# A change to a kernel

A Trainium2 kernel in raw Bass. Each change is traced through the code before it is run; then its result is given, and at the end why.

## The inputs

From the reference program:

~~~python
kernel_name = 'mk_recurrent_d4_jaxref_r8_c09f49'
~~~

The reference program's inputs, by name, type and shape:

~~~text
L0_attn_x: float32 [2, 1024, 128]
L0_attn_W_x: float32 [128, 96]
L0_attn_W_dt: float32 [64, 128]
L0_attn_b_dt: float32 [128]
L0_attn_A_log: float32 [128, 16]
L0_attn_D: float32 [128]
L0_attn_W_out: float32 [128, 128]
L0_attn_b_out: float32 [128]
L0_ffn_expert_tokens: float32 [8, 128]
L0_ffn_W1: float32 [8, 128, 512]
L0_ffn_b1: float32 [8, 512]
L0_ffn_W2: float32 [8, 512, 512]
L0_ffn_b2: float32 [8, 512]
L0_ffn_W3: float32 [8, 512, 128]
L0_ffn_b3: float32 [8, 128]
L1_attn_mask: bool [256, 256]
L1_attn_Wq: float32 [128, 128]
L1_attn_Wk: float32 [128, 128]
L1_attn_Wv: float32 [128, 128]
L1_attn_Wout: float32 [128, 128]
L1_ffn_gate_w: float32 [8, 128]
L1_ffn_w1: float32 [8, 128, 256]
L1_ffn_w2: float32 [8, 256, 128]
L1_ffn_w3: float32 [8, 128, 256]
L2_attn_Wq: float32 [128, 128]
L2_attn_bq: float32 [128]
L2_attn_Wv: float32 [128, 128]
L2_attn_bv: float32 [128]
L2_attn_anomaly_matrix: float32 [128, 128]
L2_ffn_router_w: float32 [16, 128]
L2_ffn_router_bias: float32 [16]
L2_ffn_up_proj: float32 [16, 128, 64]
L2_ffn_gate_proj: float32 [16, 128, 64]
L2_ffn_down_proj: float32 [16, 64, 128]
L2_ffn_sh_gate: float32 [128, 128]
L2_ffn_sh_up: float32 [128, 128]
L2_ffn_sh_down: float32 [128, 128]
L3_attn_time_maa_x: float32 [128]
L3_attn_time_maa_w: float32 [128]
L3_attn_time_maa_k: float32 [128]
L3_attn_time_maa_v: float32 [128]
L3_attn_time_maa_r: float32 [128]
L3_attn_time_maa_g: float32 [128]
L3_attn_time_maa_w1: float32 [128, 160]
L3_attn_time_maa_w2: float32 [5, 32, 128]
L3_attn_time_decay: float32 [128]
L3_attn_time_decay_w1: float32 [128, 64]
L3_attn_time_decay_w2: float32 [64, 128]
L3_attn_time_faaaa: float32 [2, 64]
L3_attn_Wr: float32 [128, 128]
L3_attn_Wk: float32 [128, 128]
L3_attn_Wv: float32 [128, 128]
L3_attn_Wg: float32 [128, 128]
L3_attn_Wo: float32 [128, 128]
L3_attn_ln_w: float32 [128]
L3_attn_ln_b: float32 [128]
L3_ffn_ln1_g: float32 [128]
L3_ffn_ln1_b: float32 [128]
L3_ffn_ln2_g: float32 [128]
L3_ffn_ln2_b: float32 [128]
L3_ffn_wq: float32 [128, 128]
L3_ffn_bq: float32 [128]
L3_ffn_wk: float32 [128, 128]
L3_ffn_bk: float32 [128]
L3_ffn_wv: float32 [128, 128]
L3_ffn_bv: float32 [128]
L3_ffn_wo: float32 [128, 128]
L3_ffn_bo: float32 [128]
L3_ffn_gate_w: float32 [128, 8]
L3_ffn_gate_b: float32 [8]
L3_ffn_w1: float32 [8, 128, 512]
L3_ffn_b1: float32 [8, 512]
L3_ffn_w2: float32 [8, 512, 128]
L3_ffn_b2: float32 [8, 128]
~~~

## The kernel

This version passes the check below. Parts that the changes do not touch are left out, as marked.

~~~python
from contextlib import ExitStack
import numpy as np
import concourse.bass as bass
from concourse import mybir
ALU = mybir.AluOpType
ACT = mybir.ActivationFunctionType
F32 = mybir.dt.float32
BF16 = mybir.dt.bfloat16
U32 = mybir.dt.uint32
I32 = mybir.dt.int32
AX = mybir.AxisListType
P = 128
BATCH, SEQ = 2, 1024
TOK = BATCH * SEQ
NT = TOK // P
CH = 512
NC = TOK // CH
# ... lines 18 to 21 left out
WC = 16
NWC = TOK // WC
class Layout:
    def __init__(self, parts):
        self.at, self.width = {}, 0
# ... lines 27 to 50 left out
        self.experts, self.sel, self.psum, self.scratch = experts, sel, psum, scratch
    def slot(self, i):
        return self.slots[:, i, :]
    def chunk(self, i, c):
        return self.slots[:, i, c * CH:(c + 1) * CH]
# ... lines 56 to 58 left out
    def c(self, name):
        a, p, n = CONSTS.at[name]
        return self.consts[0:p, a:a + n]
    def bank(self, b):
        return self.psum[:, b, :]
class Stage:
    def __init__(self, kit, name):
        self.kit, self.name, self.stack, self.sems = kit, name, ExitStack(), []
# ... lines 67 to 72 left out
    def block(self):
        return self.stack.enter_context(self.kit.nc.Block())
# ... lines 75 to 99 left out
        block = st.block()
        @block.sync
        def _(sp):
            sp.dma_start(kit.slot(x), x_dram).then_inc(x_loaded, 16)
            sp.dma_start(kit.small[:, :], small_dram).then_inc(arrivals.small, 16)
            sp.dma_start(flat_slots(kit, sel_slot, 3)[0:96, 0:40 * P], sel_dram).then_inc(arrivals.sel, 16)
            sp.wait_ge(x_loaded, 16)
        @block.scalar
        def _(act):
            act.dma_start(kit.consts[:, :], consts_dram).then_inc(consts_loaded, 16)
            act.wait_ge(consts_loaded, 16)
def await_small(kit, arrivals):
    with Stage(kit, "small") as st:
        block = st.block()
        @block.sync
        def _(sp):
            sp.wait_ge(arrivals.small, 16)
def cast_selectors(kit, arrivals, sel_slot):
    with Stage(kit, "sel") as st:
        block = st.block()
        @block.vector
        def _(dve):
            dve.wait_ge(arrivals.sel, 16)
            nc = kit.nc
            nc.vector.tensor_copy(kit.sel[:, :, :].rearrange("p a b -> p (a b)"), flat_slots(kit, sel_slot, 3)[0:96, 0:40 * P])
def start_experts(kit, name, sources, cols, landed):
    with Stage(kit, name) as st:
        block = st.block()
        @block.sync
        def _(sp):
            for r, source in enumerate(sources):
                sp.dma_start(kit.experts[:, r * cols:(r + 1) * cols], source).then_inc(landed[r], 16)
def layer_norm(kit, name, src, dst, square, stat, gamma=None, beta=None):
# ... lines 133 to 136 left out
        block = st.block()
        @block.tensor
        def _(pe):
            for c in range(NC):
                nc.tensor.matmul(kit.bank(c), kit.c("mean"), kit.chunk(src, c), start=True, stop=True).then_inc(mean_ready, 1)
            for c in range(NC):
                pe.wait_ge(squared, c + 1)
                nc.tensor.matmul(kit.bank(4 + c), kit.c("mean"), kit.chunk(square, c), start=True, stop=True).then_inc(var_ready, 1)
# ... lines 145 to 170 left out
def project(kit, name, jobs, fills=(), start=None):
# ... lines 172 to 174 left out
        block = st.block()
# ... lines 176 to 178 left out
        def _(sp):
            if start is not None:
                start(sp)
        @block.gpsimd
        def _(pool):
            for i, (memory, value) in enumerate(fills):
                if i >= 1:
                    pool.wait_ge(filled, i)
                nc.gpsimd.memset(memory, value).then_inc(filled, 1)
        @block.tensor
        def _(pe):
            for i, ((dst, w, src, bias, plus), c) in enumerate(steps):
                if i >= 8:
                    pe.wait_ge(by_act if i % 2 == 0 else by_dve, (i - 8) // 2 + 1)
                nc.tensor.matmul(kit.bank(i % 8), kit.w(w), kit.chunk(src, c), start=True, stop=True).then_inc(product, 1)
        @block.scalar
        def _(act):
            for i, ((dst, w, src, bias, plus), c) in enumerate(steps):
                if i % 2 == 0 and not by_dve_alone:
                    act.wait_ge(product, i + 1)
                    nc.scalar.activation(kit.chunk(dst, c), kit.bank(i % 8), ACT.Identity,
                                         bias=kit.w(bias) if bias else 0.0).then_inc(by_act, 1)
# ... lines 201 to 217 left out
        neg_abs, exped, logged, own, a_exp = map(st.sem, ("neg_abs", "exped", "logged", "own", "a_exp"))
        high_ready, rest_ready, middle_ready = map(st.sem, ("high", "rest", "middle"))
        block = st.block()
# ... lines 221 to 226 left out
        def _(pool):
            pool.wait_ge(arrivals.filled, 16)
            for j in range(NT):
                for k in range(TOP0):
                    nc.gpsimd.indirect_dma_start(slots_dram, bass.IndirectOffsetOnAxis(ap=places[:, k, j:j + 1], axis=0),
                                                 sorted_rows[:, k, j, :], None).then_inc(arrivals.scattered, 16)
# ... lines 233 to 301 left out
    index_f, first, second = field(528, 8), field(656, experts), field(912, experts)
# ... lines 303 to 313 left out
        logits, exp_in, exp_out, own = map(st.sem, ("logits", "exp_in", "exp_out", "own"))
        padded_ready, weights_ready, turned = map(st.sem, ("padded", "weights", "turned"))
        block = st.block()
        @block.gpsimd
        def _(pool):
            nc.gpsimd.memset(padded, 0.0).then_inc(padded_ready, 1)
# ... lines 320 to 399 left out
def sort_tokens(kit, name, src, gate, bias, top, block_rows, n_blocks, work, tokens, places, block_experts, weights=None):
# ... lines 401 to 412 left out
    any_e, upto, before, place, picked = (by_expert(a) for a in (768, 896, 1024, 1152, 1280))
# ... lines 414 to 422 left out
        logits, masks, own, ranks = map(st.sem, ("logits", "masks", "own", "ranks"))
        turned, copied, exp_in, exp_out = map(st.sem, ("turned", "copied", "exp_in", "exp_out"))
        block = st.block()
# ... lines 426 to 435 left out
            nc.tensor.matmul(kit.bank(1)[:, 0:N_E * NT], kit.c("earlier"), any_e.rearrange("p n j -> p (n j)"), start=True, stop=False)
# ... lines 437 to 516 left out
        block = st.block()
# ... lines 518 to 527 left out
        def _(act):
            for i in range(0, len(matrices), 2):
                act.wait_ge(spread_ready, i + 1)
                nc.scalar.activation(outs[i], kit.psum[:, 0:4, :].rearrange("p a b -> p (a b)"),
                                     ACT.Copy).then_inc(by_act, 1)
        @block.vector
        def _(dve):
            for i in range(1, len(matrices), 2):
                dve.wait_ge(spread_ready, i + 1)
                nc.vector.tensor_copy(outs[i], kit.psum[:, 4:8, :].rearrange("p a b -> p (a b)")).then_inc(by_dve, 1)
def merge(kit, name, x, s, tmp, g=None):
    nc = kit.nc
    with Stage(kit, name) as st:
        gated, own = map(st.sem, ("gated", "own"))
        block = st.block()
        @block.scalar
        def _(act):
            for c in range(NC):
                nc.scalar.activation(kit.chunk(tmp, c), kit.bank(4 + c) if g is None else kit.chunk(g, c), ACT.Silu).then_inc(gated, 1)
        @block.vector
        def _(dve):
            for c in range(NC):
                dve.wait_ge(gated, c + 1)
                nc.vector.tensor_tensor(kit.chunk(tmp, c), kit.chunk(tmp, c), kit.chunk(s, c), ALU.mult).then_inc(own, 1)
                dve.wait_ge(own, c + 1)
                nc.vector.tensor_tensor(kit.chunk(x, c), kit.chunk(x, c), kit.chunk(tmp, c), ALU.add)
HID = 512
HB = HID // P
# ... lines 556 to 563 left out
def experts_and_scan(kit, arrivals, dram, slots_dram, results_dram, block_experts, xn, h1, h2, delta, stacked, du, suffix, y,
                     decays_at, work_at, scan_at, small_at):
    nc = kit.nc
    n_blocks, n_steps = BLOCKS0, NSTATE * BATCH
# ... lines 568 to 578 left out
    x_block = [kit.slot(small_at)[:, a + r * ROWS0:a + (r + 1) * ROWS0] for r in range(2)]
    rows_out = [kit.scratch[:, CH + r * ROWS0:CH + (r + 1) * ROWS0] for r in range(2)]
# ... lines 581 to 586 left out
    with Stage(kit, "e0") as st:
        landed = [[st.sem(f"landed{n}{r}") for r in range(2)] for n in range(3)]
        rows_landed = [st.sem(f"rows_landed{r}") for r in range(X_RING)]
        hidden, gelu_done, x_turned, x_ready, expert_out, taken = map(st.sem, ("hidden", "gelu", "x_turned", "x_ready", "expert_out", "taken"))
        b_spread, c_spread, decay_ready, share_ready = map(st.sem, ("b", "c", "decay", "share"))
        b_used, scanned, shared, c_used, y_ready = map(st.sem, ("b_used", "scanned", "shared", "c_used", "y"))
        block = st.block()
# ... lines 594 to 599 left out
            def fetch_rows(b):
                if b >= X_RING:
                    sp.wait_ge(arrivals.returned[(b - X_RING) % 2], 32 * ((b - X_RING) // 2 + 1))
                sp.dma_start(rows_in[b % X_RING], slots_dram[b * ROWS0:(b + 1) * ROWS0].rearrange("(h p) n -> p h n", p=P)
                             ).then_inc(rows_landed[b % X_RING], 16)
# ... lines 605 to 627 left out
        def _(pe):
# ... lines 629 to 643 left out
                    last = nc.tensor.transpose(kit.bank(3)[:, h * P:(h + 1) * P], rows_in[b % X_RING][:, h, 0:P], kit.c("ident"))
# ... lines 645 to 669 left out
            def spread_step(k):
                for banks, row, free, done in ((4, k // 2, b_used, b_spread), (6, NSTATE + k // 2, c_used, c_spread)):
                    if k >= 1:
                        pe.wait_ge(free, k)
                    for c in range(2):
                        at = k % 2 * SEQ + c * CH
# ... lines 676 to 726 left out
        def _(dve):
            def scan_step(k):
                at = k % 2 * SEQ
# ... lines 730 to 745 left out
            def take_rows(b):
                dve.wait_ge(x_turned, b + 1)
                nc.vector.tensor_copy(x_block[b % 2], kit.bank(3)[:, 0:ROWS0]).then_inc(x_ready, 1)
            def take_result(b):
# ... lines 750 to 752 left out
                bias = ring[2][b % 2][:, HB * P:HB * P + P].unsqueeze(1).broadcast_to([P, 2, P])
# ... lines 754 to 766 left out
        def _(pool):
            def add_step(k):
                at = k % 2 * SEQ
# ... lines 770 to 773 left out
            def give_back(b):
# ... lines 775 to 784 left out
def combine(kit, name, results_dram, top, scale, func, rows_at, dst, weights=None):
    nc = kit.nc
    rows = flat_slots(kit, rows_at, top).rearrange("p (k j n) -> p k j n", k=top, n=P)
    per = NT // NC
# ... lines 789 to 791 left out
        block = st.block()
# ... lines 793 to 803 left out
        def _(sp):
            for c in range(NC):
                for k in range(top):
                    from_rows = results_dram[k * TOK + c * CH:k * TOK + (c + 1) * CH].rearrange("(j p) n -> p j n", p=P)
                    sp.dma_start(rows[:, k, c * per:(c + 1) * per, :], from_rows).then_inc(loaded[c], 16)
# ... lines 809 to 817 left out
                        last = nc.tensor.matmul(kit.bank(c)[:, j * P:(j + 1) * P], rows[:, k, c * per + j, :], kit.c("ident"),
                                                start=k == 0, stop=k == top - 1)
                last.then_inc(summed, 1)
        @block.scalar
        def _(act):
            for c in range(NC):
                act.wait_ge(summed, c + 1)
                nc.scalar.activation(kit.chunk(dst, c), kit.bank(c), func, scale=scale)
# ... lines 826 to 829 left out
        block = st.block()
        @block.vector
        def _(dve):
            for c in range(NC):
                nc.vector.tensor_tensor(kit.chunk(s, c), kit.chunk(s, c), kit.chunk(g, c), ALU.mult).then_inc(gated, 1)
            for c in range(NC):
                dve.wait_ge(gated, c + 1)
                nc.vector.tensor_tensor(kit.chunk(x, c), kit.chunk(x, c), kit.chunk(s, c), ALU.add)
PARTS = 3
GROUP = 64
TERMS = ((0, 3), (1, 2), (2, 1))
PAIR_ROWS = DH * 6
# ... lines 842 to 848 left out
def attention(kit, name, placed, scatter, xn, weights, out, q_stack, k_stack, sums, values, work):
# ... lines 850 to 861 left out
        block = st.block()
        @block.tensor
        def _(pe):
            for j in range(NT):
                nc.tensor.matmul(kit.bank(j // 4)[:, (j % 4) * P:(j % 4 + 1) * P], kit.slot(xn)[:, j * P:(j + 1) * P],
                                 kit.w(wv), start=True, stop=True).then_inc(tile_ready, 1)
# ... lines 868 to 889 left out
    PAIR_TILES = 2 * KT
# ... lines 891 to 901 left out
    with Stage(kit, name) as st:
        stacked = [st.sem(f"stacked{r}") for r in range(STACKS)]
        scores_a, maxed, max_split, max_turned = map(st.sem, ("scores_a", "maxed", "max_split", "max_turned"))
        scores_b, exped, summed, evacuated, own = map(st.sem, ("scores_b", "exped", "summed", "evacuated", "own"))
        stored, inverted = [st.sem("stored0"), st.sem("stored1")], st.sem("inverted")
        block = st.block()
# ... lines 908 to 911 left out
        def tile(n):
            p, at = divmod(n, PAIR_TILES)
            return p, at % 2, at // 2
        def weigh(pe, g, part):
            p, _, t = tile(2 * g)
            b, h = pairs[p]
            at = part * (CH // 2)
# ... lines 919 to 968 left out
        def _(pool):
            if scatter is not None:
                scatter.begin(pool)
            for p in range(n_pairs):
# ... lines 973 to 984 left out
                for a in range(2):
                    pool.wait_ge(max_turned, 2 * p + a + 1)
                    at = GROUP * a + PAIR_ROWS
# ... lines 988 to 1021 left out
        def _(sp):
            def stack(p):
# ... lines 1024 to 1026 left out
                for a in range(2):
                    h, at = h0 + a, GROUP * a
# ... lines 1029 to 1035 left out
            def store(p):
                b, h0 = pairs[p]
                sp.wait_ge(evacuated, p + 1)
                for j in range(4):
                    a, c = divmod(j, 2)
                    h, row = h0 + a, 32 * j + 16 * a
                    for dst, r in ((kit.slot(out), row), (den, row + DH)):
                        at = b * SEQ + c * CH
# ... lines 1044 to 1069 left out
        block = st.block()
# ... lines 1071 to 1092 left out
        def _(act):
            for i, (m, c) in enumerate(steps):
                act.wait_ge(product, i + 1)
                if i >= 4:
                    act.wait_ge(gated, i - 2)
                nc.scalar.activation(kit.chunk(gates, i % 4), kit.bank(2 * (i % 2)), ACT.Silu).then_inc(silu_done, 1)
# ... lines 1099 to 1114 left out
        squared, sum_ready, norm_ready, diag_ready, bcast_ready, own = map(st.sem, ("squared", "sum", "norm", "diag", "bcast", "own"))
        block = st.block()
# ... lines 1117 to 1127 left out
        def _(act):
            for c in range(NC):
                nc.scalar.activation(kit.chunk(square, c), kit.chunk(xn, c), ACT.Square).then_inc(squared, 1)
            act.wait_ge(sum_ready, 1)
            nc.scalar.activation(norm, kit.psum[:, 4, 0:NT], ACT.Sqrt).then_inc(norm_ready, 1)
# ... lines 1133 to 1139 left out
            nc.vector.tensor_tensor(diag, kit.c("ident").unsqueeze(1).broadcast_to([P, NT, P]), spread(inv, P),
                                    ALU.mult).then_inc(diag_ready, 1)
# ... lines 1142 to 1153 left out
        block = st.block()
        @block.tensor
        def _(pe):
            for j in range(NT):
                nc.tensor.matmul(kit.bank(j // 4)[:, (j % 4) * P:(j % 4 + 1) * P], kit.slot(scaled)[:, j * P:(j + 1) * P],
                                 kit.w("v2"), start=True, stop=True).then_inc(v_ready, 1)
        @block.vector
        def _(dve):
            for g in range(4):
                dve.wait_ge(v_ready, 4 * g + 4)
                nc.vector.tensor_tensor(v[:, 4 * g:4 * g + 4, :], kit.bank(g).rearrange("p (j n) -> p j n", n=P),
                                        kit.w("bv2").unsqueeze(1).broadcast_to([P, 4, P]), ALU.add)
    with Stage(kit, name) as st:
        scores, maxed, bias_ready, exped, p_turned = map(st.sem, ("scores", "maxed", "bias", "exped", "p_turned"))
        pt_copied, ctx_ready, ctx_scaled, ctx_turned, copied, own = map(st.sem, ("pt", "ctx", "ctx_scaled", "ctx_turned", "copied", "own"))
        block = st.block()
# ... lines 1170 to 1203 left out
                    nc.tensor.transpose(kit.bank(7)[:, 0:P], res[:, t, :], kit.c("ident")).then_inc(ctx_turned, 1)
# ... lines 1205 to 1240 left out
def wkv_inputs(kit, name, way, xn, xx, r, kk, v_in, g, w, v, mix, t0, t1):
    nc = kit.nc
    with Stage(kit, name + "_mix") as st:
        own, mix_ready, tanh_ready = map(st.sem, ("own", "mix", "tanh"))
        m_ready, m_used = st.sem("m"), st.sem("m_used")
        block = st.block()
        targets = (w, kk, v_in, r, g)
        @block.gpsimd
        def _(pool):
            way.begin(pool)
            for j in range(NT):
                way.tile(j)
        @block.vector
        def _(dve):
# ... lines 1255 to 1260 left out
            for n in range(5 * NC):
                s, c = n // NC, n % NC
                dve.wait_ge(m_ready, n + 1)
                nc.vector.scalar_tensor_tensor(kit.chunk(targets[s], c), kit.bank(4 + n % 4), kit.w("maa")[:, s:s + 1], kit.chunk(xx, c),
                                               ALU.add, ALU.mult).then_inc(m_used, 1)
# ... lines 1266 to 1285 left out
        def _(act):
            for n in range(2 * NC):
                m, c = (P if n < NC else 32), n % NC
                act.wait_ge(mix_ready, n + 1)
                nc.scalar.activation(kit.chunk(mix + n // NC, c)[0:m], kit.bank(c)[0:m], ACT.Tanh).then_inc(tanh_ready, 1)
    with Stage(kit, name + "_decay") as st:
        low, tanh_done, full, exp_done = map(st.sem, ("low", "tanh", "full", "exp"))
        block = st.block()
        @block.tensor
        def _(pe):
            for c in range(NC):
                nc.tensor.matmul(kit.bank(c)[0:64], kit.w("decay_w1"), kit.chunk(w, c), start=True, stop=True).then_inc(low, 1)
            for c in range(NC):
                pe.wait_ge(tanh_done, c + 1)
                nc.tensor.matmul(kit.bank(4 + c), kit.w("decay_w2"), kit.chunk(t1, c)[0:64], start=True, stop=True).then_inc(full, 1)
        @block.scalar
        def _(act):
            for c in range(NC):
                act.wait_ge(low, c + 1)
                nc.scalar.activation(kit.chunk(t1, c)[0:64], kit.bank(c)[0:64], ACT.Tanh).then_inc(tanh_done, 1)
            for c in range(NC):
                act.wait_ge(full, c + 1)
                nc.scalar.activation(kit.chunk(w, c), kit.bank(4 + c), ACT.Exp, bias=kit.w("decay")).then_inc(exp_done, 1)
                act.wait_ge(exp_done, 2 * c + 1)
# ... lines 1310 to 1316 stand in the diff
    R, K, V, W_, RD, T0, T1 = map(by_chunk, (r, kk, v, w, rd, t0, t1))
    ring = [T0, T1, by_chunk(head_decay), by_chunk(tail_decay)]
    PER = NWC // NC
    with Stage(kit, name + "_near") as st:
        pair, spread_ready, used, own = map(st.sem, ("pair", "spread", "used", "own"))
        added = st.sem("added")
        block = st.block()
        @block.vector
        def _(dve):
# ... lines 1326 to 1330 left out
            def produce(d):
# ... lines 1332 to 1342 left out
                nc.vector.tensor_tensor(T[:, :, d:], RD[:, :, d:], K[:, :, 0:WC - d], ALU.mult).then_inc(pair, 1)
# ... lines 1344 to 1360 left out
                    last = nc.tensor.matmul(total, kit.c("ident"), T[:, c * PER:(c + 1) * PER, d:], start=d == 0, stop=d == WC - 1)
# ... lines 1362 to 1377 left out
    ke = kit.slot(key_even).rearrange("p (j n) -> p j n", n=P)
    ko = kit.slot(key_odd).rearrange("p (j n) -> p j n", n=P)
    vt = kit.slot(v_tok).rearrange("p (j n) -> p j n", n=P)
    whole = kit.scratch[:, 0:NWC]
    with Stage(kit, name + "_far") as st:
        own, turned, near_taken, v_ready, keys_ready = map(st.sem, ("own", "turned", "near_taken", "v", "keys"))
        block = st.block()
        @block.vector
        def _(dve):
# ... lines 1387 to 1401 left out
            then(nc.vector.tensor_tensor_scan(kit.slot(tail_decay)[:, ::-1], kit.slot(t0)[:, ::-1], kit.slot(t1)[:, ::-1],
                                              0.0, ALU.mult, ALU.add))
            nc.vector.tensor_tensor(kit.slot(kk), kit.slot(kk), kit.slot(tail_decay), ALU.mult).then_inc(keys_ready, 1)
            for g in range(4):
                dve.wait_ge(turned, 4 * g + 4)
                bank = kit.bank(g).rearrange("p (j n) -> p j n", n=P)
                nc.vector.tensor_scalar(ke[:, 4 * g:4 * g + 4, :], bank, kit.c("even"), None, ALU.mult)
                nc.vector.tensor_scalar(ko[:, 4 * g:4 * g + 4, :], bank, kit.c("odd"), None, ALU.mult)
        @block.tensor
        def _(pe):
            for j in range(NT):
                nc.tensor.matmul(kit.bank(4 + j // 4)[:, (j % 4) * P:(j % 4 + 1) * P], kit.slot(v_in)[:, j * P:(j + 1) * P],
# ... lines 1414 to 1416 left out
            for j in range(NT):
                nc.tensor.transpose(kit.bank(j // 4)[:, (j % 4) * P:(j % 4 + 1) * P], kit.slot(kk)[:, j * P:(j + 1) * P],
                                    kit.c("ident")).then_inc(turned, 1)
        @block.scalar
        def _(act):
            for c in range(NC):
                nc.scalar.activation(kit.chunk(y, c), kit.bank(c), ACT.Copy).then_inc(near_taken, 1)
# ... lines 1424 to 1450 stand in the diff
                    row = 64 * (g % 2) + 32 * (n // 2)
                    keys = (ke, ko)[n % 2]
                    for h in range(2):
                        head = slice(64 * h, 64 * h + 64)
# ... lines 1455 to 1487 stand in the diff
        mean_ready, centered, squared, var_ready, std_ready, own = map(st.sem, ("mean", "centered", "squared", "var", "std", "own"))
        silu_done = st.sem("silu")
        block = st.block()
        @block.tensor
        def _(pe):
            for c in range(NC):
# ... lines 1494 to 1498 left out
        def _(act):
# ... lines 1500 to 1502 left out
            for c in range(NC):
                act.wait_ge(var_ready, c + 1)
                nc.scalar.activation(kit.chunk(stat, c), kit.bank(4 + c), ACT.Sqrt, bias=kit.c("eps_wkv")).then_inc(std_ready, 1)
# ... lines 1506 to 1523 left out
ROWS3 = 256
BLOCKS3 = (TOK + 8 * (ROWS3 - 1)) // ROWS3
E3_PIECES = (HID, HB, HB * P, P)
E3_COLS = sum(E3_PIECES)
E3_RING = 3
E3_ROWS = 6
E3_AHEAD = 4
class Sorted:
    def __init__(self, kit, top, dram, cols, slots_dram, results_dram, tokens, places, block_experts, rows_at, filled, coded, scattered, landed,
                 rows_landed, returned):
        self.kit, self.top, self.dram, self.cols, self.slots_dram, self.results_dram = kit, top, dram, cols, slots_dram, results_dram
# ... lines 1535 to 1544 left out
    def weights(self, b):
        r = b % E3_RING
        return self.kit.experts[:, r * self.cols:(r + 1) * self.cols]
    def rows(self, b):
        r = b % E3_ROWS
        return self.kit.slot(self.rows_at)[:, r * 2 * TAGGED:(r + 1) * 2 * TAGGED].rearrange("p (h n) -> p h n", n=TAGGED)
    def await_weights(self, engine, b):
        engine.wait_ge(self.landed[b % E3_RING], 16 * (b // E3_RING + 1))
    def await_rows(self, engine, b):
        engine.wait_ge(self.rows_landed[b % E3_ROWS], 16 * (b // E3_ROWS + 1))
    def fetch_weights(self, sp, b):
        e = sp.value_load(self.block_experts[:, b:b + 1], min_val=0, max_val=7)
        sp.dma_start(self.weights(b), self.dram[bass.ds(e, 1)].rearrange("a p n -> p (a n)")).then_inc(self.landed[b % E3_RING], 16)
    def fetch_rows(self, sp, b):
        sp.dma_start(self.rows(b), self.slots_dram[b * ROWS3:(b + 1) * ROWS3].rearrange("(h p) n -> p h n", p=P)
                     ).then_inc(self.rows_landed[b % E3_ROWS], 16)
    def start(self, sp):
        for b in range(E3_RING):
            self.fetch_weights(sp, b)
        sp.wait_ge(self.scattered, 16 * NT * self.top)
        for b in range(E3_AHEAD):
            self.fetch_rows(sp, b)
    def give_back(self, b, rows):
        for h in range(2):
# ... lines 1569 to 1670 stand in the diff
    gates, hidden_sb = ([kit.slot(work_at)[:, (a + r) * CH:(a + r + 1) * CH].rearrange("p (m t) -> p m t", t=ROWS3) for r in range(2)] for a in (0, 2))
    x_block, rows_out = ([kit.slot(blocks_at)[:, (a + r) * ROWS3:(a + r + 1) * ROWS3] for r in range(2)] for a in (0, 2))
    with Stage(kit, name) as st:
        x_turned, x_ready, gate_ready, up_ready, silu_done, gated = map(st.sem, ("x_turned", "x_ready", "gate", "up", "silu", "gated"))
        expert_out, taken = st.sem("out"), st.sem("taken")
        block = st.block()
        @block.sync
        def _(sp):
            for i in range(n_blocks):
                b = i + E3_AHEAD
                if b < n_blocks:
                    if b >= E3_ROWS:
                        sp.wait_ge(way.returned[(b - E3_ROWS) % 2], 32 * ((b - E3_ROWS) // 2 + 1))
                    way.fetch_rows(sp, b)
                b = i + E3_RING
                if b < n_blocks:
                    sp.wait_ge(expert_out, i + 1)
                    way.fetch_weights(sp, b)
            for r in range(2):
                sp.wait_ge(way.returned[r], 32 * ((n_blocks - 1 - r) // 2 + 1))
        @block.tensor
        def _(pe):
            def turn_rows(b):
                way.await_rows(pe, b)
                if b >= 2:
                    pe.wait_ge(x_ready, b - 1)
                for h in range(2):
                    last = nc.tensor.transpose(kit.bank(6 + b % 2)[:, h * P:(h + 1) * P], way.rows(b)[:, h, 0:P], kit.c("ident"))
                last.then_inc(x_turned, 1)
            def first(b):
                w = way.weights(b)
                way.await_weights(pe, b)
                pe.wait_ge(x_ready, b + 1)
                for m in range(M):
                    if b >= 1:
                        pe.wait_ge(gated, M * (b - 1) + m + 1)
                    nc.tensor.matmul(kit.bank(m)[:, 0:ROWS3], w[:, m * P:(m + 1) * P], x_block[b % 2], start=True, stop=True).then_inc(gate_ready, 1)
                    nc.tensor.matmul(kit.bank(2 + m)[:, 0:ROWS3], w[:, E1_HID + m * P:E1_HID + (m + 1) * P], x_block[b % 2],
                                     start=True, stop=True).then_inc(up_ready, 1)
            def second(b):
                w = way.weights(b)
                pe.wait_ge(gated, M * (b + 1))
                if b >= 2:
                    pe.wait_ge(taken, b - 1)
# ... lines 1715 to 1737 left out
        def _(dve):
# ... lines 1739 to 1745 left out
            def take_rows(b):
                dve.wait_ge(x_turned, b + 1)
                if b >= 2:
                    dve.wait_ge(up_ready, M * (b - 1))
                nc.vector.tensor_copy(x_block[b % 2], kit.bank(6 + b % 2)[:, 0:ROWS3]).then_inc(x_ready, 1)
            def take_result(b):
                dve.wait_ge(expert_out, b + 1)
                if b >= 2:
                    dve.wait_ge(way.returned[b % 2], 32 * (b // 2))
                nc.vector.tensor_copy(rows_out[b % 2], kit.bank(4 + b % 2)[:, 0:ROWS3]).then_inc(taken, 1)
# ... lines 1756 to 1765 left out
        def _(pool):
            for b in range(n_blocks):
                pool.wait_ge(taken, b + 1)
                way.give_back(b, rows_out[b % 2])
def finish(kit, name, results_dram, rows_at, residual, s, x, tmp, out_dram, stored):
    nc = kit.nc
    rows = kit.slot(rows_at).rearrange("p (j n) -> p j n", n=P)
    per = NT // NC
# ... lines 1774 to 1776 left out
        block = st.block()
# ... lines 1778 to 1791 left out
                    last = nc.tensor.transpose(kit.bank(c)[:, j * P:(j + 1) * P], rows[:, c * per + j, :], kit.c("ident"))
                last.then_inc(turned, 1)
        @block.scalar
        def _(act):
            for c in range(NC):
                act.wait_ge(summed, c + 1)
                nc.scalar.activation(kit.chunk(tmp, c), kit.chunk(tmp, c), ACT.Silu).then_inc(gated, 1)
# ... lines 1799 to 1816 left out
        block = st.block()
# ... lines 1818 to 1826 left out
        block = st.block()
        @block.sync
        def _(sp):
            sp.dma_start(tokens.rearrange("p k j n -> p (k j) n")[:, :, P:P + 1].bitcast(U32),
                         codes_dram.unsqueeze(2), allow_slow_non_contiguous=True).then_inc(coded, 16)
def await_rows(kit, arrivals):
    with Stage(kit, "coded") as st:
        block = st.block()
        @block.sync
        def _(sp):
            sp.wait_ge(arrivals.coded, 16)
def layer0(kit, dram, fill_dram, codes_dram, fill3_dram, slots1_dram, slots3_dram, arrivals):
    nc = kit.nc
    slots_dram = nc.dram_tensor("slots0", (BLOCKS0 * ROWS0, TAGGED), F32, kind="Internal").ap()
    results_dram = nc.dram_tensor("results0", (TOP0 * TOK + BLOCKS0 * ROWS0, P), F32, kind="Internal").ap()
# ... lines 1842 to 1850 left out
    scan_inputs(kit, arrivals, tokens, places, slots_dram, XN, low=9, delta=10, suffix=11, rows=15, stacked=14, rest=16, du=13, y=12)
    experts_and_scan(kit, arrivals, dram, slots_dram, results_dram, block_experts, XN, h1=15, h2=16, delta=10, stacked=14, du=13,
                     suffix=11, y=12, decays_at=7, work_at=17, scan_at=3, small_at=2)
# ... lines 1854 to 1856 left out
def layer1(kit, dram, codes_dram, slots_dram, arrivals):
    nc = kit.nc
    results_dram = nc.dram_tensor("results1", (TOP0 * TOK + BLOCKS0 * ROWS0, P), F32, kind="Internal").ap()
    tokens = flat_slots(kit, 15, 3)[:, 0:TOP0 * NT * TAGGED].rearrange("p (k j n) -> p k j n", k=TOP0, n=TAGGED)
    places = kit.scratch[:, 512:512 + TOP0 * NT].bitcast(U32).rearrange("p (k j) -> p k j", k=TOP0)
    weights = kit.scratch[:, 544:544 + TOP0 * NT].rearrange("p (k j) -> p k j", k=TOP0)
    block_experts = kit.scratch[0:1, 576:576 + BLOCKS0].bitcast(I32)
    way = Sorted(kit, TOP0, dram, E1_COLS, slots_dram, results_dram, tokens, places, block_experts, 5, arrivals.filled1, arrivals.coded1,
# ... lines 1865 to 1867 left out
    sort_tokens(kit, "r1", XN, "gate1", None, TOP0, ROWS3, BLOCKS0, work=3, tokens=tokens, places=places, block_experts=block_experts,
                weights=weights)
# ... lines 1870 to 1884 left out
def layer3(kit, dram, codes_dram, slots_dram, arrivals, out_dram, stored):
    nc = kit.nc
    results_dram = nc.dram_tensor("results3", (TOK + BLOCKS3 * ROWS3, P), F32, kind="Internal").ap()
    at = E3_RING * E3_COLS
    tokens = kit.experts[:, at:at + NT * TAGGED].rearrange("p (k j n) -> p k j n", k=1, n=TAGGED)
    places = kit.scratch[:, 512:512 + NT].bitcast(U32).rearrange("p (k j) -> p k j", k=1)
    block_experts = kit.scratch[0:1, 576:576 + BLOCKS3].bitcast(I32)
    way = Sorted(kit, 1, dram, E3_COLS, slots_dram, results_dram, tokens, places, block_experts, 1, arrivals.filled3, arrivals.coded3,
                 arrivals.scattered3, arrivals.experts[3], arrivals.rows3, arrivals.returned3)
    layer_norm(kit, "n3", X, XN, 3, 4)
    layer_norm(kit, "f1", XN, 3, 4, 5, "ln1_g", "ln1_b")
    attention(kit, "a3", arrivals.placed[1], None, 3, ("q3", "k3", "v3", "bq3", "bk3"), 3, q_stack=4, k_stack=7, sums=10, values=12, work=14)
    start_codes(kit, "c3", arrivals.coded3, tokens, codes_dram[:, 0:NT])
    add_bias(kit, "bv", 3, "bv3")
    project(kit, "fo", [(17, "o3", 3, "bo3", XN)])
    layer_norm(kit, "f2", 17, 3, 6, 7, "ln2_g", "ln2_b")
# ... lines 1901 to 1910 stand in the diff
    with Stage(kit, name) as st:
        block = st.block()
        @block.vector
        def _(dve):
            nc.vector.tensor_scalar(kit.slot(slot), kit.slot(slot), kit.w(bias), None, ALU.add)
def allocate(nc, ctx):
    def sb(name, shape, dt=F32):
        return ctx.enter_context(nc.sbuf_tensor(name, shape, dt))
    return Kit(nc, sb("slots", [P, SLOTS, TOK]), sb("small_sb", [P, SMALL.width]), sb("consts_sb", [P, CONSTS.width]),
               sb("experts", [P, EXPERT_COLS]), sb("sel_sb", [96, 40, P], BF16),
               ctx.enter_context(nc.psum_tensor("psum", [P, 8, CH], F32)), sb("scratch", [P, 1024]))
EXPERT_COLS = 2 * E0_COLS
def recurrent_layers(nc, x, small, consts, sel, fill0, codes0, fill3, experts0, experts1, experts2, experts3, out):
    with ExitStack() as ctx:
        kit = allocate(nc, ctx)
# ... lines 1926 to 1928 left out
        slots3 = nc.dram_tensor("slots3", (BLOCKS3 * ROWS3, TAGGED), F32, kind="Internal").ap()
# ... lines 1930 to 1978 left out
    one = np.ones((128, 128), np.float32)
# ... lines 1980 to 1984 left out
        "earlier": (p[:, None] < p[None, :]), "first_tile": np.tile(np.arange(128) % NT != 0, (128, 1)),
# ... lines 1986 to 2002 left out
    rows = np.zeros((n, TAGGED), np.uint32)
# ... lines 2004 to 2037 left out
~~~

## The check

Each version is built for the chip and then run in the instruction-level simulator with its race detector on. The run must end, and the outputs must be finite and agree with the reference within bounds. A version can fail by a data race, a semaphore race, a deadlock, NaN or inf, wrong values, a read of memory that it has not written, or a refusal by the build. The simulator fills memory that was never written with NaN and refuses most reads of bytes that still belong to an earlier tile.

## Change 1, to the kernel above

~~~diff
--- before.py
+++ after.py
@@ -1310,7 +1310,7 @@
                 nc.scalar.activation(kit.chunk(w, c), kit.chunk(w, c), ACT.Exp, scale=-1.0).then_inc(exp_done, 1)
     project(kit, name + "_rkvg", [(r, "Wr", r, None, None), (kk, "Wk", kk, None, None), (v, "Wv", v_in, None, None),
                                   (g, "Wg", g, None, None)], start=way.start)
-def wkv(kit, name, r, kk, v_in, v, w, y, rd, t0, t1, head_decay, tail_decay, key_even, key_odd, v_tok, states):
+def wkv(kit, name, r, kk, v_in, v, w, y, rd, t0, t1, head_decay, tail_decay, key_even, key_odd, v_tok):
     nc = kit.nc
     def by_chunk(slot):
         return kit.slot(slot).rearrange("p (n t) -> p n t", t=WC)
@@ -1424,27 +1424,54 @@
             for g in range(4):
                 act.wait_ge(v_ready, 4 * g + 4)
                 nc.scalar.activation(vt[:, 4 * g:4 * g + 4, :], kit.bank(4 + g).rearrange("p (j n) -> p j n", n=P), ACT.Copy)
+def wkv_state_and_experts(kit, name, way, rd, y, key_even, key_odd, v_tok, states, hidden_at, blocks_at):
+    nc = kit.nc
+    ke, ko, vt = (kit.slot(i).rearrange("p (j n) -> p j n", n=P) for i in (key_even, key_odd, v_tok))
+    whole = kit.scratch[:, 0:NWC]
     state = flat_slots(kit, states, 4).rearrange("p (n i) -> p n i", i=WKV_HEAD)
+    PER = NWC // NC
     GROUP = 4
     GROUPS = NWC // GROUP
-    with Stage(kit, name + "_state") as st:
-        kv_ready, state_ready, first_state, state_own, y_ready = map(st.sem, ("kv", "state", "first", "state_own", "y"))
+    n_blocks = BLOCKS3
+    hidden_sb = [kit.slot(hidden_at)[:, r * SEQ:(r + 1) * SEQ].rearrange("p (m t) -> p m t", t=ROWS3) for r in range(2)]
+    x_block, rows_out = ([kit.slot(blocks_at)[:, (a + r) * ROWS3:(a + r + 1) * ROWS3] for r in range(2)] for a in (0, 2))
+    w1_at, b1_at, w2_at, b2_at = (sum(E3_PIECES[:n]) for n in range(4))
+    with Stage(kit, name) as st:
+        kv_ready, state_ready, first_state, state_own, y_ready, y_taken = map(st.sem, ("kv", "state", "first", "state_own", "y", "y_taken"))
+        x_turned, x_ready, hidden, relu_done, expert_out, taken = map(st.sem, ("x_turned", "x_ready", "hidden", "relu", "out", "taken"))
         block = st.block()
         def kv(g, n):
-            return kit.bank(2 * (g % 2) + n // 2)[:, 64 * (n % 2):64 * (n % 2) + 64]
+            return kit.bank(g % 2)[:, 64 * n:64 * n + 64]
+        @block.sync
+        def _(sp):
+            for i in range(n_blocks):
+                b = i + E3_AHEAD
+                if b < n_blocks:
+                    if b >= E3_ROWS:
+                        sp.wait_ge(way.returned[(b - E3_ROWS) % 2], 32 * ((b - E3_ROWS) // 2 + 1))
+                    way.fetch_rows(sp, b)
+                b = i + E3_RING
+                if b < n_blocks:
+                    sp.wait_ge(taken, i + 1)
+                    way.fetch_weights(sp, b)
+            for r in range(2):
+                sp.wait_ge(way.returned[r], 32 * ((n_blocks - 1 - r) // 2 + 1))
         @block.tensor
         def _(pe):
             def read(g):
                 pe.wait_ge(state_ready, g + 1)
+                c = g * GROUP // PER
+                if g * GROUP % PER == 0 and c >= 2:
+                    pe.wait_ge(y_taken, c - 1)
                 for n in range(GROUP):
-                    c = g * GROUP + n
-                    at = c % PER * WC
+                    t = g * GROUP + n
+                    at = t % PER * WC
                     for h in range(2):
                         rows = slice(64 * h, 64 * h + 64)
-                        last = nc.tensor.matmul(kit.bank(4 + c // PER)[rows, at:at + WC], state[rows, c, :],
-                                                kit.slot(rd)[rows, c * WC:(c + 1) * WC], start=True, stop=True)
+                        last = nc.tensor.matmul(kit.bank(2 + c % 2)[rows, at:at + WC], state[rows, t, :],
+                                                kit.slot(rd)[rows, t * WC:(t + 1) * WC], start=True, stop=True)
                 last.then_inc(y_ready, 1)
-            for g in range(GROUPS):
+            def write(g):
                 if g >= 2:
                     pe.wait_ge(state_ready, g - 1)
                 for n in range(GROUP):
@@ -1455,33 +1482,115 @@
                         last = nc.tensor.matmul(kv(g, n)[head], keys[row:row + 32, g // 2, head], vt[row:row + 32, g // 2, head],
                                                 start=True, stop=True)
                 last.then_inc(kv_ready, 1)
-                if g >= 2:
-                    read(g - 2)
+            def turn_rows(b):
+                way.await_rows(pe, b)
+                if b >= 1:
+                    pe.wait_ge(x_ready, b)
+                for h in range(2):
+                    last = nc.tensor.transpose(kit.bank(7)[:, h * P:(h + 1) * P], way.rows(b)[:, h, 0:P], kit.c("ident"))
+                last.then_inc(x_turned, 1)
+            def first(b, m):
+                w = way.weights(b)
+                if m == 0:
+                    way.await_weights(pe, b)
+                    pe.wait_ge(x_ready, b + 1)
+                if HB * b + m >= 2:
+                    pe.wait_ge(relu_done, HB * b + m - 1)
+                nc.tensor.matmul(kit.bank(4 + m % 2)[:, 0:ROWS3], w[:, w1_at + m * P:w1_at + (m + 1) * P], x_block[b % 2],
+                                 start=True, stop=True).then_inc(hidden, 1)
+            def second(b):
+                w = way.weights(b)
+                pe.wait_ge(relu_done, HB * (b + 1))
+                if b >= 1:
+                    pe.wait_ge(taken, b)
+                for h in range(2):
+                    for k in range(HB):
+                        last = nc.tensor.matmul(kit.bank(6)[:, h * P:(h + 1) * P], hidden_sb[b % 2][:, k, h * P:(h + 1) * P],
+                                                w[:, w2_at + k * P:w2_at + (k + 1) * P], start=k == 0, stop=k == HB - 1)
+                last.then_inc(expert_out, 1)
+            turn_rows(0)
+            for i in range(GROUPS // 2):
+                write(2 * i)
+                if i < n_blocks:
+                    first(i, 0)
+                    first(i, 1)
+                if i >= 1:
+                    read(2 * i - 2)
+                if i + 1 < n_blocks:
+                    turn_rows(i + 1)
+                write(2 * i + 1)
+                if i < n_blocks:
+                    first(i, 2)
+                    first(i, 3)
+                if i >= 1:
+                    read(2 * i - 1)
+                if 1 <= i <= n_blocks:
+                    second(i - 1)
             read(GROUPS - 2)
             read(GROUPS - 1)
-        @block.vector
-        def _(dve):
-            own = 0
-            for b in range(BATCH):
-                nc.vector.memset(state[:, b * (NWC // 2), :], 0.0).then_inc(first_state, 1)
-            dve.wait_ge(first_state, BATCH)
-            for g in range(GROUPS):
+        @block.scalar
+        def _(act):
+            for b in range(n_blocks):
+                w = way.weights(b)
+                if b >= 2:
+                    act.wait_ge(expert_out, b - 1)
+                for m in range(HB):
+                    act.wait_ge(hidden, HB * b + m + 1)
+                    nc.scalar.activation(hidden_sb[b % 2][:, m], kit.bank(4 + m % 2)[:, 0:ROWS3], ACT.Relu,
+                                         bias=w[:, b1_at + m:b1_at + m + 1]).then_inc(relu_done, 1)
+        @block.vector
+        def _(dve):
+            own = [0]
+            def update(g):
                 dve.wait_ge(kv_ready, g + 1)
                 final = GROUP - 2 if (g + 1) % (GROUPS // BATCH) == 0 else GROUP - 1
                 for n in range(final + 1):
                     c = g * GROUP + n
-                    update = nc.vector.scalar_tensor_tensor(state[:, c + 1, :], state[:, c, :], whole[:, c:c + 1],
-                                                            kv(g, n), ALU.mult, ALU.add)
+                    step = nc.vector.scalar_tensor_tensor(state[:, c + 1, :], state[:, c, :], whole[:, c:c + 1],
+                                                          kv(g, n), ALU.mult, ALU.add)
                     if n < final:
-                        update.then_inc(state_own, 1)
-                        own += 1
-                        dve.wait_ge(state_own, own)
+                        step.then_inc(state_own, 1)
+                        own[0] += 1
+                        dve.wait_ge(state_own, own[0])
                     else:
-                        update.then_inc(state_ready, 1)
+                        step.then_inc(state_ready, 1)
                         dve.wait_ge(state_ready, g + 1)
-            for c in range(NC):
+            def take_y(c):
                 dve.wait_ge(y_ready, GROUPS // NC * (c + 1))
-                nc.vector.tensor_tensor(kit.chunk(y, c), kit.chunk(y, c), kit.bank(4 + c), ALU.add)
+                nc.vector.tensor_tensor(kit.chunk(y, c), kit.chunk(y, c), kit.bank(2 + c % 2), ALU.add).then_inc(y_taken, 1)
+            def take_rows(b):
+                dve.wait_ge(x_turned, b + 1)
+                if b >= 2:
+                    dve.wait_ge(hidden, HB * (b - 1))
+                nc.vector.tensor_copy(x_block[b % 2], kit.bank(7)[:, 0:ROWS3]).then_inc(x_ready, 1)
+            def take_result(b):
+                dve.wait_ge(expert_out, b + 1)
+                if b >= 2:
+                    dve.wait_ge(way.returned[b % 2], 32 * (b // 2))
+                bias = way.weights(b)[:, b2_at:b2_at + P].unsqueeze(1).broadcast_to([P, 2, P])
+                nc.vector.tensor_tensor(rows_out[b % 2].rearrange("p (h n) -> p h n", n=P),
+                                        kit.bank(6)[:, 0:ROWS3].rearrange("p (h n) -> p h n", n=P), bias, ALU.add).then_inc(taken, 1)
+            for b in range(BATCH):
+                nc.vector.memset(state[:, b * (NWC // 2), :], 0.0).then_inc(first_state, 1)
+            dve.wait_ge(first_state, BATCH)
+            take_rows(0)
+            for i in range(GROUPS // 2):
+                update(2 * i)
+                if 2 <= i <= n_blocks + 1:
+                    take_result(i - 2)
+                update(2 * i + 1)
+                if i + 1 < n_blocks:
+                    take_rows(i + 1)
+                c = i // (GROUPS // NC // 2) - 1
+                if i % (GROUPS // NC // 2) == 1 and c >= 0:
+                    take_y(c)
+            take_result(n_blocks - 1)
+            take_y(NC - 1)
+        @block.gpsimd
+        def _(pool):
+            for b in range(n_blocks):
+                pool.wait_ge(taken, b + 1)
+                way.give_back(b, rows_out[b % 2])
 def group_norm(kit, name, y, square, stat, g):
     nc = kit.nc
     with Stage(kit, name) as st:
@@ -1569,102 +1678,6 @@
             to = self.rows(b)[:, h, P:P + 1].bitcast(U32)
             self.kit.nc.gpsimd.indirect_dma_start(self.results_dram, bass.IndirectOffsetOnAxis(ap=to, axis=0), rows[:, h * P:(h + 1) * P],
                                                   None).then_inc(self.returned[b % 2], 16)
-def experts_relu(kit, name, way, hidden_at, blocks_at):
-    nc = kit.nc
-    n_blocks = BLOCKS3
-    hidden_sb = [kit.slot(hidden_at)[:, r * SEQ:(r + 1) * SEQ].rearrange("p (m t) -> p m t", t=ROWS3) for r in range(2)]
-    x_block, rows_out = ([kit.slot(blocks_at)[:, (a + r) * ROWS3:(a + r + 1) * ROWS3] for r in range(2)] for a in (0, 2))
-    w1_at, b1_at, w2_at, b2_at = (sum(E3_PIECES[:n]) for n in range(4))
-    with Stage(kit, name) as st:
-        x_turned, x_ready, hidden, relu_done, expert_out, taken = map(st.sem, ("x_turned", "x_ready", "hidden", "relu", "out", "taken"))
-        block = st.block()
-        @block.sync
-        def _(sp):
-            for i in range(n_blocks):
-                b = i + E3_AHEAD
-                if b < n_blocks:
-                    if b >= E3_ROWS:
-                        sp.wait_ge(way.returned[(b - E3_ROWS) % 2], 32 * ((b - E3_ROWS) // 2 + 1))
-                    way.fetch_rows(sp, b)
-                b = i + E3_RING
-                if b < n_blocks:
-                    sp.wait_ge(taken, i + 1)
-                    way.fetch_weights(sp, b)
-            for r in range(2):
-                sp.wait_ge(way.returned[r], 32 * ((n_blocks - 1 - r) // 2 + 1))
-        @block.tensor
-        def _(pe):
-            def turn_rows(b):
-                way.await_rows(pe, b)
-                if b >= 2:
-                    pe.wait_ge(x_ready, b - 1)
-                for h in range(2):
-                    last = nc.tensor.transpose(kit.bank(6 + b % 2)[:, h * P:(h + 1) * P], way.rows(b)[:, h, 0:P], kit.c("ident"))
-                last.then_inc(x_turned, 1)
-            def first(b):
-                w = way.weights(b)
-                way.await_weights(pe, b)
-                pe.wait_ge(x_ready, b + 1)
-                for m in range(HB):
-                    if b >= 1:
-                        pe.wait_ge(relu_done, HB * (b - 1) + m + 1)
-                    nc.tensor.matmul(kit.bank(m)[:, 0:ROWS3], w[:, w1_at + m * P:w1_at + (m + 1) * P], x_block[b % 2],
-                                     start=True, stop=True).then_inc(hidden, 1)
-            def second(b):
-                w = way.weights(b)
-                pe.wait_ge(relu_done, HB * (b + 1))
-                if b >= 2:
-                    pe.wait_ge(taken, b - 1)
-                for h in range(2):
-                    for k in range(HB):
-                        last = nc.tensor.matmul(kit.bank(4 + b % 2)[:, h * P:(h + 1) * P], hidden_sb[b % 2][:, k, h * P:(h + 1) * P],
-                                                w[:, w2_at + k * P:w2_at + (k + 1) * P], start=k == 0, stop=k == HB - 1)
-                last.then_inc(expert_out, 1)
-            for b in range(2):
-                turn_rows(b)
-            for i in range(n_blocks + 1):
-                if i < n_blocks:
-                    first(i)
-                if i >= 1:
-                    second(i - 1)
-                if i + 2 < n_blocks:
-                    turn_rows(i + 2)
-        @block.scalar
-        def _(act):
-            for b in range(n_blocks):
-                w = way.weights(b)
-                if b >= 2:
-                    act.wait_ge(expert_out, b - 1)
-                for m in range(HB):
-                    act.wait_ge(hidden, HB * b + m + 1)
-                    nc.scalar.activation(hidden_sb[b % 2][:, m], kit.bank(m)[:, 0:ROWS3], ACT.Relu,
-                                         bias=w[:, b1_at + m:b1_at + m + 1]).then_inc(relu_done, 1)
-        @block.vector
-        def _(dve):
-            def take_rows(b):
-                dve.wait_ge(x_turned, b + 1)
-                if b >= 2:
-                    dve.wait_ge(hidden, HB * (b - 1))
-                nc.vector.tensor_copy(x_block[b % 2], kit.bank(6 + b % 2)[:, 0:ROWS3]).then_inc(x_ready, 1)
-            def take_result(b):
-                dve.wait_ge(expert_out, b + 1)
-                if b >= 2:
-                    dve.wait_ge(way.returned[b % 2], 32 * (b // 2))
-                bias = way.weights(b)[:, b2_at:b2_at + P].unsqueeze(1).broadcast_to([P, 2, P])
-                nc.vector.tensor_tensor(rows_out[b % 2].rearrange("p (h n) -> p h n", n=P),
-                                        kit.bank(4 + b % 2)[:, 0:ROWS3].rearrange("p (h n) -> p h n", n=P), bias, ALU.add).then_inc(taken, 1)
-            for b in range(2):
-                take_rows(b)
-            for i in range(n_blocks + 1):
-                if i >= 1:
-                    take_result(i - 1)
-                if i + 2 < n_blocks:
-                    take_rows(i + 2)
-        @block.gpsimd
-        def _(pool):
-            for b in range(n_blocks):
-                pool.wait_ge(taken, b + 1)
-                way.give_back(b, rows_out[b % 2])
 def experts_swiglu_sorted(kit, name, way, n_blocks, work_at, blocks_at):
     nc = kit.nc
     M = E1_HID // P
@@ -1901,10 +1914,10 @@
     sort_tokens(kit, "r3", 3, "gate3", "gate_b3", 1, ROWS3, BLOCKS3, work=8, tokens=tokens, places=places, block_experts=block_experts)
     wkv_inputs(kit, "w3", way, XN, xx=2, r=3, kk=4, v_in=5, g=6, w=7, v=8, mix=9, t0=14, t1=15)
     wkv(kit, "w3", r=3, kk=4, v_in=5, v=8, w=7, y=9, rd=2, t0=10, t1=11, head_decay=12, tail_decay=13, key_even=14,
-        key_odd=15, v_tok=16, states=10)
+        key_odd=15, v_tok=16)
+    wkv_state_and_experts(kit, "e3", way, rd=2, y=9, key_even=14, key_odd=15, v_tok=16, states=10, hidden_at=3, blocks_at=4)
     group_norm(kit, "gn", 9, 3, 4, 6)
     project(kit, "o3", [(RES, "Wo", 9, None, None)])
-    experts_relu(kit, "e3", way, hidden_at=3, blocks_at=4)
     finish(kit, "fin", results_dram, rows_at=5, residual=17, s=RES, x=X, tmp=6, out_dram=out_dram, stored=stored)
 def add_bias(kit, name, slot, bias):
     nc = kit.nc
~~~

### Trace

1. The diff by hunk.
- `wkv` loses `states`; its state stage moves out.
- `wkv_state_and_experts` is new. `kv(g, n)` moves from bank `2*(g%2)+n//2` to bank `g%2`, columns 64n. Y moves from banks 4..7 to `2 + c % 2` with new semaphore `y_taken`. Hidden uses banks 4 and 5, expert output bank 6, turned rows bank 7.
- `read`/`write` are split and interleaved with `turn_rows`, `first(b, m)` and `second`. ACT, SP and Pool streams join, and DVE gains `take_y`, `take_rows` and `take_result`.
- `experts_relu` is removed. `layer3` calls the merged stage before `group_norm`, with slots 3 and 4 for hidden data and blocks.

2. Constants. `BLOCKS3 = (2048 + 2040)//256 = 15`. NWC = 128, GROUPS = 32, PER = 32, and the outer loops make 16 trips. Bank 0 or 1 holds 4*64 = 256 fp32 columns, within 512. The two Y banks hold 32*16 = 512 columns each. Both fit.

3. Do slots collide after the move? State takes 10..13; rd 2, y 9, keys 14 and 15, v_tok 16, gate 6. Slots 3 and 4 held r and kk. The last printed use of kk is its transpose into key banks in `_far`; r is used in `_near`. `group_norm(kit, "gn", 9, 3, 4, 6)` takes 3 and 4 only afterwards, and SP ends the merged stage with waits on both `returned` semaphores. Hidden fills 2*1024 columns of slot 3; x_block and rows_out fill 1024 of slot 4. Fetched rows stay in slot 1. `whole`, scratch 0:128, misses `block_experts` at 576. `finish` reads slot 5 and `results_dram` later. Nothing overlaps in the printed lines.

4. Can the interleaving deadlock?
- Trip 0: PE runs `turn_rows(0)`, `write(0)`, then `first(0,0)` wanting x_ready 1. DVE reaches `take_rows(0)` after its memsets, needing only x_turned 1. PE then does `turn_rows(1)` (x_ready 1) and `write(1)`.
- Trip i = 8: `write(16)` wants state_ready 15, from DVE trip 7. `first(8,0)` wants x_ready 9; `take_rows(8)` is at the end of DVE trip 7, with `turn_rows(8)` in PE trip 7. `second(7)` wants taken 7, so `take_result(6)`, which is in DVE trip 8 after `update(16)`; that needs `write(16)`, already issued, and expert_out 7 from PE trip 7.
- Last trip 15: `second(14)` runs because `1 <= i <= n_blocks`; DVE does `take_result(13)` there and `take_result(14)` after the loop. Fifteen results are taken.
- SP: weights 3 wait for taken 1, produced in DVE trip 2, and are needed in PE trip 3. Rows 6 wait for returned[0] 32, from block 0, and are needed in PE trip 5. No cycle appears.

5. Is Y overwritten early? `take_y` runs at i = 5, 9, 13 for c = 0, 1, 2, then c = 3 at the end. It wants y_ready 8, 16, 24, 32; reads 7, 15, 23 occur in PE trips 4, 8, 12. `read(16)` refills bank 2 only after y_taken 1, and `read(24)` bank 3 only after y_taken 2. The wait `pe.wait_ge(y_taken, c - 1)` closes both reuses.

6. Expert banks. Hidden step j = 4b+m waits relu_done j-1, so step j-2 has left the same bank. Bank 6 waits taken b before `second(b)`; bank 7 waits x_ready b. For x_block, `hidden >= 4(b-1)` covers all matmuls of b-2; hidden_sb is guarded by expert_out b-1, and rows_out by returned[b%2] at 32*(b//2). Weight reuse waits taken, which follows the bias read. ACT reads and DVE reads sit in different banks.

7. Old `kv` across groups: `write(g)` waits state_ready g-1, meaning `update(g-2)` finished reading bank g%2. At g = 15, final = 2, so state 64 keeps its memset. Engine against engine is ordered.

8. What of TensorE against itself inside one `write`? The operands are `keys[row:row + 32, ...]` with `row = 64 * (g % 2) + 32 * (n // 2)`. For g = 0: n = 0, 1 read partitions 0..31, row tile 0; n = 2, 3 read 32..63, row tile 32. Each outputs to `kv(g, n)[head]`, partitions 0..63 for h = 0 and 64..127 for h = 1.
Before, n//2 chose bank 0 or 1, and g%2 chose banks 2 and 3 for row tiles 64 and 96: one bank per row tile. Now n = 1 writes bank 0 columns 64:128 from row tile 0, and n = 2 writes bank 0 columns 128:192 from row tile 32, on the same partitions.

9. Does something order these? Only the last matmul carries `kv_ready`, and no PE wait lies inside the n loop. Issue order is no remedy: the Trainium skill's PSUM page says different row tiles may not access one bank at the same time, that software must synchronise them, and that such writes to one bank and quadrant raise a collision. The TensorE page adds that matmuls on distinct row groups run concurrently, starting about 4 ns apart. Disjoint columns do not help, since conflict is by bank and quadrant. For g = 1 the same holds for row tiles 64 and 96 in bank 1.

10. Could `read` show this sharing to be harmless? It uses row tiles 0 and 64 in one bank, but its outputs `[rows, at:at + WC]` go to partitions 0..63 and 64..127 respectively. The quadrants differ, so it is not the same case. Other new matmuls use the full 128 rows and separate banks.

11. Would values be wrong otherwise? Each `kv` matmul has start and stop true, so clearing written bits in the shared bank loses no sum. DVE reads stored data after `kv_ready`. The arithmetic agrees with the old stage.

12. Weighing: slots, waits and counts close. The remaining fault is the pair of row tiles in `kit.bank(g % 2)`, present from the first `write(0)` and in all 32 groups. The forecast is a PSUM bank conflict reported as a race. The doubt is whether the detector compares two TensorE writes on different row tiles; if it does not, nothing else found would stop a pass.

Verdict before the run: it fails with a data race (chance of passing: 36 in 100).

### Result

The version failed with a data race.

~~~text
PsumBankConflict: PSUM bank conflict (core 0): PE WRITE(psum) and the earlier PE WRITE(psum) both use PSUM bank 0, partitions 0-31, and nothing orders them: the earlier instruction is PE instruction #6170 and engine PE is only synchronized with PE instructions through #6165. PSUM collision: two Tensor Engine matmuls from different row tiles (stationary operands at SBUF partitions 0 and 32, tiling mode 32x64) write the same PSUM bank quadrant (partitions 0-63 and 0-63) without ordering. The PE array runs different row tiles of one tiling mode concurrently; on trn2 this is NRT error 1004 (PSUM_COLLISION) at 4 or more fp32 columns per matmul and silently wrong sums at 1-2 columns.
Prior Instruction I-21781 :  PE Matmult out=[dt.float32@psum_set+64:[[4096, 64], [1, 64]]] in=[dt.float32@slots_set+32768:[[36864, 32], [1, 64]], dt.float32@slots_set+30720:[[36864, 32], [1, 64]]] start_tensor_calc=True stop_tensor_calc=True tile_size=(32, 64) tile_position=(0, 0) 
Current Instruction I-21783 :  PE Matmult out=[dt.float32@psum_set+128:[[4096, 64], [1, 64]]] in=[dt.float32@slots_set+1212416:[[36864, 32], [1, 64]], dt.float32@slots_set+1208320:[[36864, 32], [1, 64]]] start_tensor_calc=True stop_tensor_calc=True tile_size=(32, 64) tile_position=(32, 0) 
~~~

## Trying a fix

Steps 8 and 9 found this: the prior write at `psum_set+64` is n = 1 from row tile 0, the current one at `psum_set+128` is n = 2 from row tile 32. The four free-standing banks are gone, so a repair must order each `write`'s halves.

~~~diff
--- before.py
+++ after.py
@@ -1439,4 +1439,5 @@
     with Stage(kit, name) as st:
         kv_ready, state_ready, first_state, state_own, y_ready, y_taken = map(st.sem, ("kv", "state", "first", "state_own", "y", "y_taken"))
+        kv_half = st.sem("kv_half")
         x_turned, x_ready, hidden, relu_done, expert_out, taken = map(st.sem, ("x_turned", "x_ready", "hidden", "relu", "out", "taken"))
         block = st.block()
@@ -1476,4 +1477,7 @@
                     pe.wait_ge(state_ready, g - 1)
                 for n in range(GROUP):
+                    if n == 2:
+                        last.then_inc(kv_half, 1)
+                        pe.wait_ge(kv_half, g + 1)
                     row = 64 * (g % 2) + 32 * (n // 2)
                     keys = (ke, ko)[n % 2]
~~~

The last matmul of n = 1 now raises `kv_half`, and PE waits for g + 1 before n = 2, so the two row tiles never write one bank unordered. Group g + 2 reuses the bank only after `update(g)`. The wait depends on work already issued, so no cycle arises, and one semaphore is added. The risk is a second fault in the merged streams that the first one hid; the banks and counts recounted show none. Chance of passing: 87 in 100.

The patched version passed the check.

The pass confirms that ordering n = 1 before n = 2 in `write` removes the reported conflict and that no second fault showed in the simulator; the patched version was not run on a chip. It cures the fault. It gives up the overlap of the two row tiles within a group, and keeps the merged streams and the bank packing. `kv` is another place to mend: one bank per row tile, once two of banks 2 to 7 are freed. So the words "a repair must order each `write`'s halves" are too strong: that holds only while both row tiles share a bank.

## Why change 1 failed

The rule is that of the message and of the Trainium skill's PSUM page: different row tiles of one tiling mode may not write one bank and quadrant without ordering, disjoint columns included. Before the change, `2 * (g % 2) + n // 2` gave each row tile its own bank, so no wait was needed. A chip would meet this fault: each matmul has 64 fp32 columns, and the PSUM page measures error 1004 at 4 or more.

The trace in hindsight. Step 8 decided it, and step 9 closed off issue order and disjoint columns. The first result settles the doubt in step 12: the detector does compare two TensorE writes on different row tiles. Steps 4 to 7 and step 10 agree with the pass of the patched version, which leaves the slots, the other banks, the waits of the streams and `read` as they were. Step 3 rested on printed lines only for the last uses of slots 3 and 4, with parts of `_near` and `_far` left out.

To carry over. When PSUM outputs are packed into fewer banks, list for each bank and quadrant the start partition of every matmul's operands. Two row tiles of one tiling mode there need an ordering, or separate banks or quadrants, even with disjoint columns.
